# A change to a kernel

A Trainium2 kernel in raw Bass. Each change is traced through the code before it is run; then its result is given, and at the end why.

## The inputs

From the reference program:

~~~python
kernel_name = 'mk_adaln_ffn_d2_seqx_r4_870a35'
~~~

The reference program's inputs, by name, type and shape:

~~~text
x: float32 [4, 512, 512]
fside_BxSxS_0: float32 [4, 512, 512]
cond_512: float32 [4, 128]
L0_cond_w: float32 [512]
L0_cond_u: float32 [512]
L0_ffn_gate_w: float32 [16, 512]
L0_ffn_w1: float32 [16, 352, 512]
L0_ffn_w2: float32 [16, 512, 352]
L0_ffn_w3: float32 [16, 352, 512]
L0_ffn_sw1: float32 [704, 512]
L0_ffn_sw2: float32 [512, 704]
L0_ffn_sw3: float32 [704, 512]
L1_cond_w: float32 [512]
L1_cond_u: float32 [512]
L1_ffn_w1: float32 [2048, 512]
L1_ffn_b1: float32 [2048]
L1_ffn_ln_g: float32 [2048]
L1_ffn_ln_b: float32 [2048]
L1_ffn_w2: float32 [512, 2048]
L1_ffn_b2: float32 [512]
~~~

## The kernel

This version passes the check below. Parts that the changes do not touch are left out, as marked.

~~~python
from contextlib import ExitStack
import concourse.bass as bass
from concourse import mybir
P = 128
F32 = mybir.dt.float32
F32R = mybir.dt.float32r
BF16 = mybir.dt.bfloat16
F16 = mybir.dt.float16
I32 = mybir.dt.int32
ALU = mybir.AluOpType
ACT = mybir.ActivationFunctionType
AX_X = mybir.AxisListType.X
B, T, C = 4, 512, 512
CK = C // P
TT = T // P
NT = B * TT
E, TOPK = 16, 2
F = 352
FT = 3
SF = 704
SFT = 6
INNER = 2048
# ... lines 23 to 34 stand in the diff
    return bass.ds(i, n)
def f32(ap):
    return ap.bitcast(F32)
def build(nc, xT, kT, x, cond, wu, gate, sw13, sw2, w13, w2, wp, b1, lng, lnb, b2, out,
          xslots, yslots, yshared):
    with ExitStack() as ctx:
        base = nc.sbuf_base
        base += -base % 64
        top = [base]
        def region(nbytes):
            at = top[0]
            top[0] += nbytes + (-nbytes % 32)
            return at
        def at(name, shape, dt, offset):
            return nc.alloc_sbuf_tensor_at(name, shape, dt, offset=offset)
# ... lines 50 to 54 left out
        def place(offset, tensors):
            got = []
            for name, shape, dt in tensors:
                got.append(at(name, shape, dt, offset))
                offset += size(shape, dt) + (-size(shape, dt) % 64)
            return got, offset
# ... lines 61 to 67 left out
        weight = keep("weight", [P, TOPK, NT], F32)
        slot = keep("slot", [P, TOPK, NT], I32)
        block_expert = keep("block_expert", [1, NBLK + 1], I32)
        fresh = keep("fresh", [1, NBLK + 1], I32)
        turn_before = keep("turn_before", [1, NBLK + 1], I32)
        turn = keep("turn", [1, NBLK + 1], I32)
        unit_out = keep("unit_out", [P, B, CK], F32)
        unit_u = keep("unit_u", [P, B, CK], F32)
        wscale = keep("wscale", [P, 2], F32)
        winv = keep("winv", [P, 2, NPIECE], F32)
# ... lines 78 to 84 stand in the diff
        ratio = at("ratio", [P, B * CK, T], F32, Bx)
# ... lines 86 to 91 stand in the diff
        class Sems:
            def __init__(self, tag):
                self.tag, self.made = tag, {}
            def __getitem__(self, name):
                if name not in self.made:
                    self.made[name] = nc.alloc_semaphore(name=f"{self.tag}_{name}")
                return self.made[name]
        with ExitStack() as st:
# ... lines 100 to 106 left out
            def _(sp):
# ... lines 108 to 110 left out
            def _(pool):
# ... lines 112 to 117 left out
            def _(pe):
# ... lines 119 to 122 left out
            def _(act):
# ... lines 124 to 131 left out
            def _(dve):
# ... lines 133 to 146 left out
        NUNIT = CK * B
        def wkv(s, bufs, ps_d):
# ... lines 149 to 183 left out
            def mix_dve(dve, u):
# ... lines 185 to 189 left out
                wait(dve, s["mixed_ready"], u)
                for j in range(2):
                    dve.tensor_tensor_scan(fw[:, j], held, ev[:, p, j], 0.0,
                                           ALU.mult, ALU.add).then_inc(s["step"], 1)
                for j in range(2):
                    dve.tensor_tensor_scan(bw[:, j, ::-1], held, ev[:, p, j, ::-1], 0.0,
                                           ALU.mult, ALU.add).then_inc(s["step"], 1)
                dve.wait_ge(s["step"], steps * u + 4)
                dve.scalar_tensor_tensor(out=fw[:, :, 0:T - 1], in0=bw[:, :, 1:T], scalar=d, in1=fw[:, :, 0:T - 1],
                                         op0=ALU.mult, op1=ALU.add).then_inc(s["step"], 1)
                dve.wait_ge(s["uv_ready"], u + 1)
                dve.wait_ge(s["step"], steps * u + 5)
                dve.tensor_tensor(fw[:], fw[:], uv[:, p], ALU.add).then_inc(s["step"], 1)
# ... lines 203 to 209 left out
                wait(dve, s["mixed_read"], u - 1)
                wait(dve, s["x_lo"], u - 1)
# ... lines 212 to 218 stand in the diff
                ("k_in", [P, 2, T], F32), ("x_in", [P, 2, T], F32),
                ("ev", [P, 2, 2, T], F32),
# ... lines 221 to 224 left out
            ps_d = st.enter_context(nc.psum_tensor("ps_d", [P, B * CK], F32))
            load, load_k, prep_dve, prep_act, prep_pool, mix_dve = wkv(s, bufs, ps_d)
            mixed = bufs[-1]
            (s13h, s13l, s2h, s2l), _ = place(A, [
                ("s13h", [P, 2, CK, SF], F32R), ("s13l", [P, 2, CK, SF], F32R),
# ... lines 230 to 240 stand in the diff
                ("top", [P, NT], F32), ("cand", [P, NT, E], F32), ("chosen", [P, TOPK, NT, E], F32),
                ("rank", [P, NT, E], F32), ("many", [P, E, NT], F32), ("blocks", [P, E], F32),
                ("ends", [P, E], F32), ("first", [P, E], F32), ("slotf", [P, TOPK, NT], F32),
                ("count", [P, E], F32), ("past", [1, NBLK + 1, E], F32), ("owner", [1, NBLK + 1], F32),
                ("change", [1, NBLK + 1], F32), ("changes", [1, NBLK + 1], F32), ("wtotal", [P, 2], F32),
# ... lines 246 to 271 left out
            def _(sp):
# ... lines 273 to 276 left out
                for n, (src, _, _, rows, cols) in enumerate(pieces):
                    if n >= 4:
                        sp.wait_ge(s["piece_lo"], n - 3)
                    sp.dma_start(stage[0:rows, n % 4, 0:cols], src).then_inc(s[f"piece_in{n % 4}"], 16)
                    if n in (3, 7, 11):
                        load(sp, n // 4 + 2)
                sp.wait_ge(s["zero"], 1)
                def raw_loads(m0):
                    for m in (m0, m0 + 1):
                        wait(sp, s["abs_summed"], m - 1)
                        sp.dma_start(raw[:, m % 2], wp[m]).then_inc(s[f"raw_in{m % 2}"], 16)
                for b in range(1, B + 1):
                    for u in range(5 if b == 1 else CK * b + 3, min(CK * (b + 1) + 3, NUNIT)):
# ... lines 290 to 294 left out
                        if u == 5:
                            sp.wait_ge(s["piece_lo"], len(pieces))
# ... lines 297 to 304 stand in the diff
                        sp.dma_start(yshared[y], y_sb[:, t % 2]).then_inc(s[f"y_out{t % 2}"], 16)
            @block.gpsimd
            def _(pool):
# ... lines 308 to 316 left out
                def make_tables():
                    pool.wait_ge(s["mixed_ready"], NUNIT)
                    pool.memset(ones_b[:], 1.0).then_inc(s["tables"], 1)
                    pool.wait_ge(s["tables"], 1)
                    pool.affine_select(out=below[:], in_=ones_b[:], compare_op=ALU.is_gt, fill=0.0, base=0,
                                       pattern=[[1, P]], channel_multiplier=-1).then_inc(s["tables"], 1)
                    pool.iota(index16[:], pattern=[[1, E]], base=-E, channel_multiplier=0,
                              allow_small_or_imprecise_dtypes=True).then_inc(s["tables"], 1)
                    pool.iota(full[:], pattern=[[P, NT]], base=0, channel_multiplier=0,
                              allow_small_or_imprecise_dtypes=True).then_inc(s["tables"], 1)
                    pool.iota(block_no[:], pattern=[[1, NBLK + 1]], base=0, channel_multiplier=0,
# ... lines 328 to 337 stand in the diff
                for b in range(B + 1):
                    for c in range(CK):
                        if b < B:
                            x_lo(b, c)
                        if CK * b + c + 2 < NUNIT:
                            prep_pool(pool, CK * b + c + 2)
                        for n in range(cut[c], cut[c + 1]) if b == 0 else ():
                            _, hi, lo, rows, cols = pieces[n]
                            pool.wait_ge(s["piece_hi"], n + 1)
                            pool.tensor_tensor(lo, stage[0:rows, n % 4, 0:cols], f32(hi), ALU.subtract).then_inc(s["piece_lo"], 1)
                        if b == B - 1 and c == CK - 1:
                            make_tables()
# ... lines 350 to 362 stand in the diff
                    u = CK * b + c
                    act.wait_ge(s["mixed_ready"], u + 1)
                    wait(act, s["up_done"], SFT * (b - 1))
                    act.activation(xh[:, b % 2, c], mixed[:, c % 2], ACT.Copy).then_inc(s["x_hi"], 1)
                    act.wait_ge(s["turned"], u + 1)
                    if b == B - 1 and c == 0:
                        act.wait_ge(s["cleared"], 16 * -(-NBLK // CLEAR))
                    act.activation(tok[:, TT * b:TT * (b + 1), c * P:(c + 1) * P], ps_t[:], ACT.Copy).then_inc(s["tok_ready"], 1)
                def tanh(b, f):
# ... lines 372 to 374 left out
                    if f < 2:
                        wait(act, s[f"y_out{f}"], 16 * 2 * b)
                    act.activation(th[0:r, f % 2], ps_u[0:r, f % 2, 0], ACT.Tanh, scale=0.5).then_inc(s["tanh"], 1)
                def h_hi(b, f):
                    n = SFT * b + f
                    r = rows_of(f)
                    act.wait_ge(s["hidden"], n + 1)
                    wait(act, s["down_done"], TT * b)
                    act.activation(hh[0:r, f], hf[0:r, f % 2], ACT.Copy).then_inc(s["h_hi"], 1)
                def evict(b, t):
                    y = TT * b + t
                    act.wait_ge(s["down_done"], y + 1)
                    wait(act, s[f"y_out{t % 2}"], 16 * (2 * b + t // 2))
                    act.activation(y_sb[:, t % 2], ps_y[:], ACT.Copy).then_inc(s["y_evicted"], 1)
                def sum_abs(m):
                    act.wait_ge(s[f"raw_in{m % 2}"], 16 * (m // 2 + 1))
                    wait(act, s["abs_summed"], m)
# ... lines 392 to 394 left out
                for b in range(B + 1):
                    for c in range(CK):
# ... lines 397 to 405 left out
                        for n in range(cut[c], cut[c + 1]) if b == 0 else ():
                            _, hi, _, rows, cols = pieces[n]
# ... lines 408 to 423 left out
            def _(dve):
                def hidden(b, f):
                    n = SFT * b + f
                    r = rows_of(f)
                    dve.wait_ge(s["tanh"], n + 1)
                    dve.scalar_tensor_tensor(out=th[0:r, f % 2], in0=th[0:r, f % 2], scalar=1.0, in1=ps_u[0:r, f % 2, 0],
                                             op0=ALU.add, op1=ALU.mult).then_inc(s["silu"], 1)
                    dve.wait_ge(s["silu"], n + 1)
                    wait(dve, s["h_lo"], n - 1)
                    dve.scalar_tensor_tensor(out=hf[0:r, f % 2], in0=th[0:r, f % 2], scalar=0.5, in1=ps_u[0:r, f % 2, 1],
                                             op0=ALU.mult, op1=ALU.mult).then_inc(s["hidden"], 1)
# ... lines 435 to 443 left out
                def choose():
# ... lines 445 to 460 left out
                    dve.tensor_tensor(mask[:], chosen[:, 0], chosen[:, 1], ALU.add).then_inc(s["mask"], 1)
                def place_rows():
                    dve.wait_ge(s["ranked"], 1)
                    step(dve.tensor_copy(count[:], ps_l[:, 0:E]))
                    step(dve.tensor_tensor(many[:], count[:].unsqueeze(2).to_broadcast([P, E, NT]),
                                           full[:].unsqueeze(1).to_broadcast([P, E, NT]), ALU.is_gt))
                    step(dve.tensor_reduce(blocks[:], many[:], AX_X, ALU.add))
                    step(dve.tensor_tensor_scan(ends[:], ones[:, 0:E], blocks[:], 0.0, ALU.mult, ALU.add))
                    step(dve.tensor_tensor(first_[:], ends[:], blocks[:], ALU.subtract))
                    step(dve.tensor_scalar(first_[:], first_[:], float(P), None, ALU.mult))
                    step(dve.tensor_tensor(rank[:], ps_r, over_tiles(first_[:]), ALU.add))
                    for k in range(TOPK):
# ... lines 473 to 478 stand in the diff
                    step(dve.tensor_scalar(owner[:], owner[:], float(E - 1), None, ALU.min))
                    step(dve.tensor_copy(block_expert[:], owner[:]))
                    dve.memset(change[:, 0:1], 0.0).then_inc(s["change0"], 1)
                    step(dve.tensor_tensor(change[:, 1:], owner[:, 1:], owner[:, 0:NBLK], ALU.is_gt))
                    dve.wait_ge(s["change0"], 1)
                    step(dve.tensor_tensor_scan(changes[:], ones[0:1, 0:NBLK + 1], change[:], 0.0, ALU.mult, ALU.add))
# ... lines 485 to 513 left out
            def _(pe):
                def turn(b, c):
# ... lines 516 to 581 left out
        with ExitStack() as st:
            shared_out = [s["y_out0"], s["y_out1"]]
            s = Sems("e")
            NU, ND = CK, FT
            NG = NU + ND
            NROWS = 3
            PER = 3
            (wuh, wul, wdh, wdl), end = place(A, [
                ("wuh", [P, 2, CK, 2 * F], F32R), ("wul", [P, 2, CK, 2 * F], F32R),
# ... lines 591 to 597 stand in the diff
                ("ev1", [P, 2, T], F32),
                ("uv1", [P, 2, T], F32),
                ("fw1", [P, 2, T], F32), ("bw1", [P, 2, T], F32),
                ("piece0", [P, PIECE], F32)])
            assert end <= W, (end, W)
            (k_in, piece1), end = place(W + 32768, [("k_in1", [P, 2, T], F32), ("piece1", [P, PIECE], F32)])
# ... lines 604 to 610 left out
            ps_3 = st.enter_context(nc.psum_tensor("ps_3", [P, 2, 512], F32))
# ... lines 612 to 635 left out
            def is_first(i):
                return type(i) is int and i == 0
# ... lines 638 to 643 left out
            def when_fresh(eng, i, turns, load_):
                changed = eng.value_load(fresh[0:1, ds(i)], min_val=0, max_val=1)
                with eng.If(changed > 0):
                    load_(i, eng.value_load(turns[0:1, ds(i)], min_val=0, max_val=E - 1))
            @block.sync
            def _(sp):
                def weights(i, before):
                    e = sp.value_load(block_expert[0:1, ds(i)], min_val=0, max_val=E - 1)
                    for j in range(NU):
                        if not is_first(i):
                            sp.wait_ge(*lo_count(before, j))
                        sp.dma_start(rawu[:, j], w13[ds(e), j].rearrange("a p n -> p (a n)")).then_inc(s[f"wu_in{j}"], 16)
                    for j in range(ND):
                        if not is_first(i):
                            sp.wait_ge(s["pool_lo"], NG * before + NU + j + 1)
# ... lines 659 to 666 stand in the diff
                    sp.dma_start(k_in[:, p], k_units[ds(u)].rearrange("a p t -> p (a t)")).then_inc(s[f"k_in{p}"], 16)
                def piece_load(m, p, first):
                    if not first:
                        sp.wait_ge(s["ternary"], m - 1)
                    sp.dma_start(piece[p][:], wp[ds(m)].rearrange("a p n -> p (a n)")).then_inc(s[f"w_in{p}"], 16)
                def store(i, p):
                    sp.wait_ge(s["y_evicted"], i + 1)
# ... lines 674 to 681 stand in the diff
                        k_load(u + 1, (p + 1) % 2, False)
# ... lines 683 to 689 stand in the diff
                    k_load(p, p, True)
                    piece_load(p, p, True)
                when_fresh(sp, 1, turn_before, weights)
                every_block(sp, body)
                for i in range(NBLK - 3, NBLK):
                    store(i, i % 2)
                sp.wait_ge(s["y_out0"], 16 * ((NBLK + 1) // 2))
                sp.wait_ge(s["y_out1"], 16 * (NBLK // 2))
            @block.gpsimd
            def _(pool):
                def split(i, n):
                    for j in range(NU):
                        pool.wait_ge(s["wu_hi"], NU * n + j + 1)
                        pool.tensor_tensor(buffer(wul, n, j), rawu[:, j], f32(buffer(wuh, n, j)), ALU.subtract).then_inc(s["pool_lo"], 1)
                    for j in range(ND):
                        r = rows(j)
# ... lines 706 to 713 stand in the diff
                    act.wait_ge(s["clipped"], 2 * u + 1)
                    act.activation(ev[:, 1], ev[:, 1], ACT.Exp).then_inc(s["exped"], 1)
                    act.wait_ge(s["clipped"], 2 * u + 2)
                    act.activation(uv[:, 1], uv[:, 1], ACT.Exp).then_inc(s["exped"], 1)
                def a_hi(i, p, two_before):
                    act.wait_ge(s["x_turned"], i + 1)
# ... lines 720 to 722 left out
                def b_hi(i, p):
# ... lines 724 to 726 left out
                    act.activation(bh[:, p], ps_h[:, 0:FT], ACT.Copy).then_inc(s["b_hi"], 1)
                def evict(i, p):
# ... lines 729 to 731 left out
                    else:
                        act.wait_ge(shared_out[p], 16 * NT // 2)
                    act.activation(y_sb[:, p], ps_o[:], ACT.Copy).then_inc(s["y_evicted"], 1)
                def split_up(i, n):
                    for j in range(NU):
# ... lines 737 to 739 left out
                        act.activation(buffer(wuh, n, j), rawu[:, j], ACT.Copy).then_inc(s["wu_hi"], 1)
# ... lines 741 to 791 left out
                evict(NBLK - 1, (NBLK - 1) % 2)
            @block.vector
            def _(dve):
                def a_lo(i, p):
                    dve.wait_ge(s["a_hi"], i + 1)
                    dve.tensor_tensor(al[:, p], ps_x[:], f32(ah[:, p]), ALU.subtract).then_inc(s["a_lo"], 1)
# ... lines 798 to 811 stand in the diff
                    if not is_first(u):
                        dve.wait_ge(s["step"], STEPS * (u - 1) + 6)
                    dve.wait_ge(s[f"k_in{p}"], 8 * (u - p) + 16)
                    dve.tensor_scalar(ev[:, 1], k_in[:, p], 30.0, None, ALU.min).then_inc(s["clipped"], 1)
                    dve.tensor_scalar(uv[:, 1], k_in[:, p], u1[:, ds(u)], 30.0, ALU.add, ALU.min).then_inc(s["clipped"], 1)
                def scan(u, to, j, back):
                    d = ps_d[:, ds(u)].to_broadcast([P, T])
                    o, i_ = (to[:, j, ::-1], ev[:, j, ::-1]) if back else (to[:, j], ev[:, j])
                    dve.tensor_tensor_scan(o, d, i_, 0.0, ALU.mult, ALU.add).then_inc(s["step"], 1)
# ... lines 821 to 825 left out
                def early(u, p, part):
# ... lines 827 to 831 left out
                    if part == 1:
                        dve.wait_ge(s["step"], STEPS * u + 4)
                        dve.scalar_tensor_tensor(out=fw[:, :, 0:T - 1], in0=bw[:, :, 1:T], scalar=decay1[:, ds(u)],
                                                 in1=fw[:, :, 0:T - 1], op0=ALU.mult, op1=ALU.add).then_inc(s["step"], 1)
                        dve.wait_ge(s[f"w_in{p}"], 8 * (u - p) + 16)
                        dve.tensor_scalar(piece[p][:], piece[p][:], winv1[:, ds(u)], -1.0, ALU.mult, ALU.max).then_inc(s["scaled"], 1)
                    if part == 2:
                        dve.wait_ge(s["scaled"], u + 1)
                        dve.tensor_scalar(piece[p][:], piece[p][:], 1.0, ROUND, ALU.min, ALU.add).then_inc(s["rounded"], 1)
                        if type(u) is not int or u < NUNIT - 1:
                            clip(u + 1, 1 - p)
                def late(u, p, part):
# ... lines 844 to 850 left out
                    if part == 1:
# ... lines 852 to 855 left out
                        dve.tensor_tensor(fw[:], fw[:], uv[:], ALU.add).then_inc(s["step"], 1)
                        dve.wait_ge(s["step"], STEPS * u + 6)
                        dve.tensor_scalar(fw[:, 1], fw[:, 1], 1e-8, None, ALU.max).then_inc(s["step"], 1)
                    if part == 2:
                        dve.wait_ge(s["step"], STEPS * u + 7)
                        dve.reciprocal(fw[:, 1], fw[:, 1]).then_inc(s["step"], 1)
                def body(i, p, u, part, held, at):
                    pu = (p - part) % 2
# ... lines 864 to 870 stand in the diff
                dve.memset(hid[:, F:FT * P], 0.0).then_inc(s["up_done"], 1)
                dve.memset(hid[:, 0:F], 0.0).then_inc(s["down_done"], 1)
# ... lines 873 to 882 left out
            def _(pe):
                def turn_x(i, q, nth):
                    pe.wait_ge(s[f"rows_in{q}"], 16 * nth + 16)
# ... lines 886 to 889 left out
                    last.then_inc(s["x_turned"], 1)
                def turn_h(i):
                    pe.wait_ge(s["hidden"], i + 1)
# ... lines 893 to 938 left out
        with ExitStack() as st:
            s = Sems("f")
            RING, LEAD = 4, 5
            groups = [(t, t + 2) for t in range(0, NT, 2)]
            group_of = {t: g for g, v in enumerate(groups) for t in range(*v)}
            STATS = 6
            (x1, hid5, pre, lng_sb, hq), end = place(A, [
# ... lines 946 to 953 stand in the diff
            (out_sb, xqT, xq, ident_h, wh, half), end = place(W + 32768, [
                ("out_sb", [P, 2, C], F32), ("xqT", [P, 2, CK, P], BF16), ("xq", [P, C], F16),
                ("ident_h", [P, P], F16), ("wh", [P, 1], F32), ("half", [P, NT], F32)])
            assert end <= Y
            (acols, arow, junk1), end = place(Y, [
                ("acols", [P, RING, BR], F32R), ("arow", [BR, 2, P], F32R), ("junk1", [P, C], BF16)])
# ... lines 960 to 962 left out
            stats_, end = place(top[0], [(n, [P, NT], F32) for n in names])
# ... lines 964 to 966 left out
            braw = at("braw", [BR, INNER], F32, A + 4 * (NT * C + 2 * INNER))
            ps_i = st.enter_context(nc.psum_tensor("ps_i", [P, INNER], F32))
            ps_k = st.enter_context(nc.psum_tensor("ps_k", [P, IK // 2, P], F16))
            ps_z = st.enter_context(nc.psum_tensor("ps_z", [P, C], F32))
            ps_r = st.enter_context(nc.psum_tensor("ps_rt", [P, CK, P], F32))
            ps_m = st.enter_context(nc.psum_tensor("ps_m", [P, 512], F32))
# ... lines 973 to 983 stand in the diff
                for t in range(FIRST, LAST + 1):
# ... lines 985 to 1021 stand in the diff
                    pool.dma_start(x1[:, t], b2.to_broadcast([P, C]), accum_op=ALU.add).then_inc(s[f"b2_added{t % 2}"], 16)
                def step(t):
# ... lines 1024 to 1034 stand in the diff
                        pool.memset(half[:], -0.5).then_inc(s["filled"], 1)
                    if t == FIRST + 1:
                        pool.tensor_copy(ident_h[:], ident[:]).then_inc(s["filled"], 1)
                        pool.wait_ge(s["filled"], 4)
                    g = t + LEAD - 1
                    if there(g) and g % 2:
# ... lines 1041 to 1047 left out
            def _(act):
                def turned_half(t, h):
                    act.wait_ge(s["h_turned"], 2 * t + h + 1)
                    wait(act, s["down_done"], t)
                    n = IK // 2
                    act.activation(hqT[:, h * n:(h + 1) * n], ps_k[:], ACT.Copy, bias=-ROUND16).then_inc(s["hqT"], 1)
                def step(t):
                    if t == FIRST + 1:
                        act.wait_ge(s["b_in"], 48)
                        act.activation(brow[:], braw[:], ACT.Copy, scale=0.5).then_inc(s["brow"], 1)
                    if there(t):
                        p = t % 2
                        act.wait_ge(s["up_done"], t + 1)
                        wait(act, s["hq"], t - 1)
                        wait(act, s["sq"], 2 * t - 3)
                        act.activation(hid5[:, p], ps_i[:], ACT.Tanh, scale=col(halfalpha, t)).then_inc(s["tanh"], 1)
                    if there(t - 1):
                        act.wait_ge(s["normed"], t)
                        act.activation(junk[:, 1], hid5[:, (t - 1) % 2], ACT.Square, accum_out=col(hsum, t - 1)).then_inc(s["sq"], 1)
                        act.wait_ge(s["sq"], 2 * t - 1)
                        act.activation(col(ms2, t - 1), col(hsum, t - 1), ACT.Copy, bias=EPS, scale=1.0 / INNER).then_inc(s["sq"], 1)
                    if there(t):
                        act.wait_ge(s["silu2"], t + 1)
                        act.activation(hid5[:, p], pre[:], ACT.Gelu, scale=col(halfalpha, t), accum_out=col(gsum, t)).then_inc(s["mid"], 1)
                        act.wait_ge(s["mid"], 4 * t + 1)
                        act.activation(col(negmu, t), col(gsum, t), ACT.Copy, scale=-1.0 / INNER).then_inc(s["mid"], 1)
                        act.wait_ge(s["mid"], 4 * t + 2)
                        act.activation(junk[:, 0], hid5[:, p], ACT.Square, bias=col(negmu, t), accum_out=col(vsum, t)).then_inc(s["mid"], 1)
                        act.wait_ge(s["mid"], 4 * t + 3)
                        act.activation(col(msv, t), col(vsum, t), ACT.Copy, bias=EPS, scale=1.0 / INNER).then_inc(s["mid"], 1)
# ... lines 1078 to 1080 left out
                    if there(g):
                        act.wait_ge(s["z1"], 2 * g + 1)
                        wait(act, s["sq1"], g)
                        act.activation(junk1[:], z1[:, g % RING], ACT.Square, scale=0.5, accum_out=col(ssq, g)).then_inc(s["sq1"], 1)
# ... lines 1085 to 1088 left out
                    if there(t + 2):
                        act.wait_ge(s["stat"], STATS * group_of[t + 2] + 2)
# ... lines 1091 to 1097 stand in the diff
                        turned_half(t - 1, 1)
                    if there(t + 2):
                        act.wait_ge(s["x_turned"], t + 3)
                        wait(act, s["up_done"], t + 1)
                        act.activation(xqT[:, t % 2], ps_q, ACT.Copy, bias=-ROUND16).then_inc(s["xqT"], 1)
                        act.activation(arow[:, t % 2], ps_a, ACT.Copy).then_inc(s["xqT"], 1)
# ... lines 1104 to 1116 stand in the diff
                    wait(dve, s["xq"], t - RING + 1)
                    wait(dve, s["sq1"], t - RING + 1)
                    dve.scalar_tensor_tensor(out=z1[:, t % RING], in0=sig[:, t % 2], scalar=1.0,
                                             in1=ps_r[:].rearrange("p c n -> p (c n)"),
                                             op0=ALU.add, op1=ALU.mult).then_inc(s["z1"], 1)
                    dve.wait_ge(s["z1"], 2 * t + 1)
                    dve.tensor_reduce(col(amax1, t), z1[:, t % RING], AX_X, ALU.max, apply_absolute_value=True).then_inc(s["z1"], 1)
                def stats(g):
                    a, b = groups[g]
                    v, q = slice(a, b), slice(a % RING, a % RING + b - a)
                    dve.wait_ge(s["z1"], 2 * b)
# ... lines 1128 to 1138 left out
                    wait(dve, s["x_turned"], b - RING)
                    if g == 0:
                        dve.wait_ge(s["filled"], 4)
                    dve.tensor_copy(acols[:, q, 0:65:64], ia[:, v].unsqueeze(2).to_broadcast([P, b - a, 2])).then_inc(s["stat"], 1)
                    dve.wait_ge(s["stat"], STATS * g + 5)
                    dve.tensor_tensor(f32(acols[:, q, 32]), ia[:, v], f32(acols[:, q, 0]), ALU.subtract).then_inc(s["stat"], 1)
                def step(t):
                    p = t % 2
                    if t == FIRST:
                        dve.tensor_scalar(wh[:], wscale[:, 0:1], 0.25, None, ALU.mult).then_inc(s["wh"], 1)
                    if t == FIRST + 2:
                        dve.wait_ge(s["brow"], 1)
                        dve.scalar_tensor_tensor(out=brow[64:65], in0=braw[64:65], scalar=0.5, in1=f32(brow[64:65]),
                                                 op0=ALU.mult, op1=ALU.subtract).then_inc(s["brow_lo"], 1)
                    if there(t):
                        dve.wait_ge(s["tanh"], t + 1)
                        wait(dve, s["normed"], t)
                        wait(dve, s["mid"], 4 * t - 3)
                        dve.scalar_tensor_tensor(out=pre[:], in0=hid5[:, p], scalar=1.0, in1=ps_i[:],
                                                 op0=ALU.add, op1=ALU.mult).then_inc(s["silu2"], 1)
                    if there(t + LEAD - 1):
                        mix(t + LEAD - 1)
                    if there(t - 2):
                        o = t - 2
                        dve.wait_ge(s["down_done"], o + 1)
                        dve.wait_ge(s["beta"], o + 1)
                        dve.wait_ge(s[f"b2_added{p}"], 16 * (o // 2 + 1))
                        wait(dve, s[f"out{p}"], 16 * (o // 2))
                        dve.scalar_tensor_tensor(out=out_sb[:, p], in0=ps_z[:], scalar=col(beta, o), in1=x1[:, o],
                                                 op0=ALU.mult, op1=ALU.add).then_inc(s["out_ready"], 1)
                    if there(t):
                        if t == 0:
                            dve.wait_ge(s["rows_in"], 32)
# ... lines 1172 to 1183 stand in the diff
                        dve.scalar_tensor_tensor(out=hid5[:, p], in0=pre[:], scalar=col(rstd, t), in1=lnb_sb[:],
                                                 op0=ALU.mult, op1=ALU.add).then_inc(s["normed"], 1)
                        dve.wait_ge(s["normed"], t + 1)
                        dve.tensor_reduce(col(amax2, t), hid5[:, p], AX_X, ALU.max, apply_absolute_value=True).then_inc(s["tail"], 1)
                        dve.wait_ge(s["tail"], 3 * t + 1)
                        dve.tensor_scalar(col(m2, t), col(amax2, t), 1.0 / 127.0, TINY / 127.0, ALU.mult, ALU.max).then_inc(s["tail"], 1)
                        dve.wait_ge(s["tail"], 3 * t + 2)
                        dve.reciprocal(col(quant2, t), col(m2, t)).then_inc(s["tail"], 1)
                        dve.wait_ge(s["tail"], 3 * t + 3)
                        wait(dve, s["h_turned"], 2 * t)
                        dve.tensor_scalar(hq[:], hid5[:, p], col(quant2, t), ROUND16, ALU.mult, ALU.add).then_inc(s["hq"], 1)
# ... lines 1195 to 1199 left out
            def _(pe):
                def up(t):
                    pe.wait_ge(s["xqT"], 2 * t + 1)
                    wait(pe, s["silu2"], t)
# ... lines 1204 to 1252 left out
def laid_out(inputs):
# ... lines 1254 to 1258 left out
    def column(v):
# ... lines 1260 to 1289 left out
    args.append(nc.dram_tensor("xslots", (SLOTS, C), F32, kind="Internal").ap())
    args.append(nc.dram_tensor("yslots", (SLOTS, C), F32, kind="Internal").ap())
    args.append(nc.dram_tensor("yshared", (NT, P, C), F32, kind="Internal").ap())
# ... lines 1293 to 1295 left out
~~~

## The check

Each version is built for the chip and then run in the instruction-level simulator with its race detector on. The run must end, and the outputs must be finite and agree with the reference within bounds. A version can fail by a data race, a semaphore race, a deadlock, NaN or inf, wrong values, a read of memory that it has not written, or a refusal by the build. The simulator fills memory that was never written with NaN and refuses most reads of bytes that still belong to an earlier tile.

## Change 1, to the kernel above

~~~diff
--- before.py
+++ after.py
@@ -23,12 +23,14 @@
 IK = INNER // P
 NBLK = (B * T * TOPK + E * (P - 1)) // P
 SLOTS = NBLK * P
+ROW = C + 1
 PIECE = 1024
 NPIECE = C * INNER // P // PIECE
 NW = 2 * NPIECE
 ROUND = 12582912.0
 EPS = 1e-5
 ROUND16 = 1536.0
+HIDDEN = 0.5
 TINY = 1e-5 * EPS ** 0.5
 BR = P
 def ds(i, n=1):
@@ -78,7 +80,7 @@
         A = region(2 * 4 * (2 * CK * SF + SFT * C))
         Bx = region(2 * 2 * CK * T * 4)
         Ch = region(2 * SFT * T * 4)
-        D = region(NT * C * 4)
+        D = region(NT * ROW * 4)
         W = region(40960)
         Y = region(2 * C * 4)
         assert top[0] <= nc.sbuf_usable_end, (top[0], nc.sbuf_usable_end)
@@ -86,6 +88,7 @@
         wq = at("wq", [P, NW, PIECE], BF16, W)
         w1q, w2q = wq[:, 0:NPIECE], wq[:, NPIECE:NW]
         y_sb = at("y_sb", [P, 2, C], F32, Y)
+        xrows = nc.dram_tensor("xrows", (SLOTS, ROW), F32, kind="Internal").ap()
         def wait(eng, sem, value):
             if type(value) is not int or value > 0:
                 eng.wait_ge(sem, value)
@@ -212,7 +215,7 @@
                 dve.scalar_tensor_tensor(out=mixed[:, p], in0=fw[:, 0], scalar=unit_out[:, b, c:c + 1], in1=fw[:, 1],
                                          op0=ALU.mult, op1=ALU.mult).then_inc(s["mixed_ready"], 1)
             return load, load_k, prep_dve, prep_act, prep_pool, mix_dve
-        tok = at("tok", [P, NT, C], F32, D)
+        tok = at("tok", [P, NT, ROW], F32, D)
         with ExitStack() as st:
             s = Sems("m")
             bufs, _ = place(W, [
@@ -230,11 +233,12 @@
                 ("s2h", [P, SFT, C], F32R), ("s2l", [P, SFT, C], F32R)])
             (xh, xl), _ = place(Bx, [("xh", [P, 2, CK, T], F32R), ("xl", [P, 2, CK, T], F32R)])
             (hh, hl), _ = place(Ch, [("hh", [P, SFT, T], F32R), ("hl", [P, SFT, T], F32R)])
-            stage = at("stage", [P, 4, SF], F32, D + 8 * C * 4)
-            zero = at("zero", [P, C], F32, D + (NT - 1) * C * 4)
+            stage = at("stage", [P, 4, SF], F32, D + 8 * ROW * 4)
+            zero = at("zero", [P, ROW], F32, D + (NT - 2) * ROW * 4 + 8)
             CLEAR = 5
-            raw = at("raw", [P, 2, PIECE], F32, D + 2 * TT * C * 4)
-            junk2 = at("junk2", [P, PIECE], BF16, D + 3 * TT * C * 4)
+            HALF = NT // 2
+            raw = at("raw", [P, 2, PIECE], F32, D + 2 * TT * ROW * 4)
+            junk2 = at("junk2", [P, PIECE], BF16, D + 3 * TT * ROW * 4 + 16)
             tables, tend = place(W, [
                 ("below", [P, P], BF16), ("ones_b", [P, P], BF16), ("mask", [P, NT, E], BF16),
                 ("index16", [P, E], F32), ("full", [P, NT], F32), ("block_no", [1, NBLK + 1], F32),
@@ -297,8 +301,8 @@
                             raw_loads(0)
                         n = min(CLEAR, NBLK - CLEAR * (u - 5))
                         if n > 0:
-                            sp.dma_start(xslots.rearrange("(n p) c -> p n c", p=P)[:, CLEAR * (u - 5):CLEAR * (u - 5) + n],
-                                         zero[:].unsqueeze(1).to_broadcast([P, n, C])).then_inc(s["cleared"], 16)
+                            sp.dma_start(xrows.rearrange("(n p) c -> p n c", p=P)[:, CLEAR * (u - 5):CLEAR * (u - 5) + n],
+                                         zero[:].unsqueeze(1).to_broadcast([P, n, ROW])).then_inc(s["cleared"], 16)
                     for t in range(TT):
                         y = TT * (b - 1) + t
                         sp.wait_ge(s["y_evicted"], y + 1)
@@ -328,10 +332,16 @@
                               allow_small_or_imprecise_dtypes=True).then_inc(s["tables"], 1)
                 def scatter(n0, n1):
                     for n in range(n0, n1):
-                        t, k = n // TOPK, n % TOPK
+                        k, t = n // NT, n % NT
+                        h = t // HALF
+                        if k and t % HALF == 0:
+                            pool.wait_ge(s[f"scattered{h}"], 16 * HALF)
+                            pool.tensor_scalar(tok[:, t:t + HALF, C], weight[:, 1, t:t + HALF], HIDDEN, None,
+                                               ALU.mult).then_inc(s["column"], 1)
+                            pool.wait_ge(s["column"], 2 + h)
                         pool.indirect_dma_start(
-                            xslots, bass.IndirectOffsetOnAxis(ap=slot[:, k, t:t + 1], axis=0),
-                            tok[:, t], None).then_inc(s["scattered"], 16)
+                            xrows, bass.IndirectOffsetOnAxis(ap=slot[:, k, t:t + 1], axis=0),
+                            tok[:, t], None).then_inc(s[f"scattered{h}"], 16)
                 pool.memset(zero[:], 0.0).then_inc(s["zero"], 1)
                 prep_pool(pool, 0)
                 prep_pool(pool, 1)
@@ -350,13 +360,15 @@
                             pool.wait_ge(s["cleared"], 16 * -(-NBLK // CLEAR))
                             pool.wait_ge(s["tok_ready"], NUNIT)
                             pool.wait_ge(s["slots"], 1)
+                            pool.wait_ge(s["column"], 1)
                             scatter(0, 8)
                         for f in tiles_of(b, c):
                             h_lo(b - 1, f)
                             if b == B and f < SFT - 2:
                                 scatter(3 * f + 8, 3 * f + 11)
                 scatter(3 * (SFT - 2) + 8, NT * TOPK)
-                pool.wait_ge(s["scattered"], 16 * NT * TOPK)
+                for h in range(2):
+                    pool.wait_ge(s[f"scattered{h}"], 16 * HALF * TOPK)
             @block.scalar
             def _(act):
                 def x_hi(b, c):
@@ -473,6 +485,8 @@
                         step(dve.tensor_tensor(cand[:], chosen[:, k], rank[:], ALU.mult))
                         step(dve.tensor_reduce(slotf[:, k], cand[:], AX_X, ALU.add))
                     dve.tensor_copy(slot[:], slotf[:]).then_inc(s["slots"], 1)
+                    dve.wait_ge(s["tok_ready"], NUNIT)
+                    dve.tensor_scalar(tok[:, :, C], weight[:, 0], HIDDEN, None, ALU.mult).then_inc(s["column"], 1)
                     step(dve.tensor_tensor(past[:], ends[0:1].unsqueeze(1).to_broadcast([1, NBLK + 1, E]),
                                            block_no[:].unsqueeze(2).to_broadcast([1, NBLK + 1, E]), ALU.is_le))
                     step(dve.tensor_reduce(owner[:], past[:], AX_X, ALU.add))
@@ -591,7 +605,7 @@
                 ("wdh", [P, 2, FT, C], F32R), ("wdl", [P, 2, FT, C], F32R)])
             assert end <= Bx
             (rawu, rawd, rows_in, hid, ah, al, bh, ev, uv, fw, bw, piece0), end = place(Ch, [
-                ("rawu", [P, CK, 2 * F], F32), ("rawd", [P, FT, C], F32), ("rows_in", [P, NROWS, C], F32),
+                ("rawu", [P, CK, 2 * F], F32), ("rawd", [P, FT, C], F32), ("rows_in", [P, NROWS, ROW], F32),
                 ("hid", [P, FT * P], F32),
                 ("ah", [P, 2, CK, P], F32R), ("al", [P, 2, CK, P], F32R),
                 ("bh", [P, 2, FT, P], F32R),
@@ -659,8 +673,8 @@
                         sp.dma_start(rawd[0:rows(j), j], w2[ds(e), j * P:j * P + rows(j)].rearrange("a p n -> p (a n)")).then_inc(s[f"wd_in{j}"], 16)
                 def rows_load(i, q, first):
                     if not first:
-                        sp.wait_ge(s["x_turned"], i - NROWS + 1)
-                    sp.dma_start(rows_in[:, q], xslots[ds(i * P, P)]).then_inc(s[f"rows_in{q}"], 16)
+                        sp.wait_ge(s["hidden"], i - NROWS + 1)
+                    sp.dma_start(rows_in[:, q], xrows[ds(i * P, P)]).then_inc(s[f"rows_in{q}"], 16)
                 def k_load(u, p, first):
                     if not first:
                         sp.wait_ge(s["uv_ready"], u - 1)
@@ -674,8 +688,8 @@
                     sp.dma_start(yslots[ds(i * P, P)], y_sb[:, p]).then_inc(s[f"y_out{p}"], 16)
                 def body(i, p, u, part, held, at):
                     ahead = not (type(i) is int and i >= NBLK - 2)
-                    if not (type(i) is int and i >= NBLK - NROWS):
-                        rows_load(i + NROWS, part, False)
+                    if ahead:
+                        rows_load(i + 2, (part + 2) % NROWS, is_first(i))
                     if not (type(i) is int and i < 3):
                         store(i - 3, 1 - p)
                     if part == 0 and (type(u) is not int or 1 <= u < NUNIT - 1):
@@ -683,7 +697,7 @@
                         piece_load(u + 1, (p + 1) % 2, False)
                     if ahead:
                         when_fresh(sp, i + 2, turn_before, weights)
-                for q in range(NROWS):
+                for q in range(2):
                     rows_load(q, q, True)
                 weights(0, 0)
                 for p in range(2):
@@ -706,8 +720,13 @@
                         pool.wait_ge(s["wd_hi"], ND * n + j + 1)
                         pool.tensor_tensor(buffer(wdl, n, j)[0:r], rawd[0:r, j], f32(buffer(wdh, n, j)[0:r]), ALU.subtract).then_inc(s["pool_lo"], 1)
                 split(0, 0)
-                with pool.Fori(1, NBLK) as i:
+                with pool.Fori(1, NBLK // 3) as i:
                     when_fresh(pool, i, turn, split)
+                for b in range(B):
+                    pool.dma_start(yshared[TT * b:TT * (b + 1)], x[TT * b:TT * (b + 1)], accum_op=ALU.add).then_inc(s["x_added"], 16)
+                with pool.Fori(NBLK // 3, NBLK) as i:
+                    when_fresh(pool, i, turn, split)
+                pool.wait_ge(s["x_added"], 16 * B)
             @block.scalar
             def _(act):
                 def exps(u):
@@ -798,14 +817,14 @@
                 def b_lo(i, p):
                     dve.wait_ge(s["b_hi"], i + 1)
                     dve.tensor_tensor(bl[:, p], ps_h[:, 0:FT], f32(bh[:, p]), ALU.subtract).then_inc(s["b_lo"], 1)
-                def hidden(i, p):
+                def hidden(i, p, q):
                     dve.wait_ge(s["tanh"], i + 1)
                     dve.scalar_tensor_tensor(out=gatev[:], in0=gatev[:], scalar=1.0, in1=ps_1[:, p, 0:F],
                                              op0=ALU.add, op1=ALU.mult).then_inc(s["silu"], 1)
                     dve.wait_ge(s["silu"], i + 1)
                     if not is_first(i):
                         dve.wait_ge(s["h_turned"], i)
-                    dve.scalar_tensor_tensor(out=hid[:, 0:F], in0=gatev[:], scalar=0.5, in1=ps_3[:, p, 0:F],
+                    dve.scalar_tensor_tensor(out=hid[:, 0:F], in0=gatev[:], scalar=rows_in[:, q, C:ROW], in1=ps_3[:, p, 0:F],
                                              op0=ALU.mult, op1=ALU.mult).then_inc(s["hidden"], 1)
                 STEPS = 8
                 def clip(u, p):
@@ -864,7 +883,7 @@
                     if not is_last(i):
                         a_lo(i + 1, 1 - p)
                     early(u, pu, part)
-                    hidden(i, p)
+                    hidden(i, p, part)
                     if not is_first(i):
                         b_lo(i - 1, 1 - p)
                     late(u, pu, part)
@@ -946,8 +965,8 @@
                 ("x1", [P, NT, C], F32), ("hid5", [P, 2, INNER], F32), ("pre", [P, INNER], F32),
                 ("lng_sb", [P, INNER], F32), ("hq", [P, INNER], F16)])
             assert end <= Bx
-            (lnb_sb, ya, yb, z1, brow, hqT, junk, sig), end = place(Ch, [
-                ("lnb_sb", [P, INNER], F32), ("ya", [P, RING, C], F32), ("yb", [P, RING, C], F32),
+            (lnb_sb, z1, brow, hqT, junk, sig), end = place(Ch, [
+                ("lnb_sb", [P, INNER], F32),
                 ("z1", [P, RING, C], F32), ("brow", [BR, INNER], F32R), ("hqT", [P, IK, P], BF16),
                 ("junk", [P, 2, INNER], BF16), ("sig", [P, 2, C], F32)])
             assert end <= W
@@ -973,11 +992,9 @@
             ps_a = ps_m[:, 0:P]
             ps_q = ps_m[:, 2 * P:4 * P].bitcast(F16).rearrange("p (c n) -> p c n", c=CK)
             block = st.enter_context(nc.Block())
-            FIRST, LAST = -LEAD - 2, NT + 1
+            FIRST, LAST = -LEAD - 3, NT + 1
             def there(t):
                 return 0 <= t < NT
-            def nth(t):
-                return t // RING + 1
             def col(v, t):
                 return v[:, t:t + 1]
             def steps(step):
@@ -985,37 +1002,37 @@
                     step(t)
             @block.sync
             def _(sp):
-                def base(t):
-                    if t >= RING:
-                        sp.wait_ge(s["summed"], 2 * (t - RING + 1))
-                    sp.dma_start(x1[:, t], yshared[t]).then_inc(s[f"base_in{t % RING}"], 16)
+                def base(t, n):
+                    sp.dma_start(x1[:, t:t + n], yshared[t:t + n].rearrange("t p c -> p t c")).then_inc(s[f"base_in{t // RING}"], 16)
                 def store(t):
                     sp.wait_ge(s["out_ready"], t + 1)
                     sp.dma_start(out[t], out_sb[:, t % 2]).then_inc(s[f"out{t % 2}"], 16)
                 for t in range(RING):
-                    base(t)
+                    base(t, 1)
                 sp.dma_start(lng_sb[:], lng.to_broadcast([P, INNER])).then_inc(s["rows_in"], 16)
                 sp.dma_start(lnb_sb[:], lnb.to_broadcast([P, INNER])).then_inc(s["rows_in"], 16)
                 sp.wait_ge(s["filled"], 1)
                 for r in (0, 32, 64):
                     sp.dma_start(braw[r:r + 1], b1).then_inc(s["b_in"], 16)
+                for t in range(RING, NT, RING):
+                    base(t, RING)
                 for t in range(FIRST, LAST + 1):
                     if there(t - 2):
                         store(t - 2)
-                    if t + LEAD + RING >= RING and there(t + LEAD + RING):
-                        base(t + LEAD + RING)
                 for p in range(2):
                     sp.wait_ge(s[f"out{p}"], 16 * NT // 2)
             @block.gpsimd
             def _(pool):
-                def gather(t):
-                    p = t % RING
-                    wait(pool, s["summed"], 2 * (t - RING + 1))
-                    for k, dst in enumerate((ya, yb)):
-                        pool.indirect_dma_start(dst[:, p], None, yslots, bass.IndirectOffsetOnAxis(
-                            ap=slot[:, k, t:t + 1], axis=0)).then_inc(s[f"gathered{p}"], 16)
-                    pool.wait_ge(s[f"base_in{p}"], 16 * nth(t))
-                    pool.dma_start(x1[:, t], x[t], accum_op=ALU.add).then_inc(s[f"gathered{p}"], 16)
+                def gather(t, k):
+                    if k == 0:
+                        if t < RING or t % RING == 0:
+                            pool.wait_ge(s[f"base_in{t // RING}"], 16 * (t + 1 if t < RING else 1))
+                        wait(pool, s["gathered0"], 16 * t)
+                    else:
+                        pool.wait_ge(s["gathered0"], 16 * (t + 1))
+                        wait(pool, s["gathered1"], 16 * t)
+                    pool.indirect_dma_start(x1[:, t], None, yslots, bass.IndirectOffsetOnAxis(
+                        ap=slot[:, k, t:t + 1], axis=0), compute_op=ALU.add).then_inc(s[f"gathered{k}"], 16)
                 def add_b2(t):
                     pool.wait_ge(s["sigx"], t + 1)
                     wait(pool, s["out_ready"], t - 1)
@@ -1024,11 +1041,17 @@
                     if there(t - 1):
                         pool.wait_ge(s["sq"], 2 * t)
                         pool.tensor_tensor(col(r2, t - 1), col(ms2, t - 1), half[:, 0:1], ALU.pow).then_inc(s["r2"], 1)
+                        pool.wait_ge(s["r2"], t)
+                        pool.wait_ge(s["tail"], 3 * t - 1)
+                        pool.tensor_scalar(col(beta, t - 1), col(m2, t - 1), col(r2, t - 1), wscale[:, 1:2],
+                                           ALU.mult, ALU.mult).then_inc(s["beta"], 1)
                     if there(t):
                         pool.wait_ge(s["mid"], 4 * t + 4)
                         pool.tensor_tensor(col(rstd, t), col(msv, t), half[:, 0:1], ALU.pow).then_inc(s["rstd"], 1)
                     if there(t + LEAD + 2):
-                        gather(t + LEAD + 2)
+                        gather(t + LEAD + 2, 1)
+                    if there(t + LEAD + 3):
+                        gather(t + LEAD + 3, 0)
                     if t == FIRST:
                         pool.memset(braw[:], 0.0).then_inc(s["filled"], 1)
                         pool.memset(f32(acols[:]), 0.0).then_inc(s["filled"], 1)
@@ -1091,7 +1114,7 @@
                         wait(act, s["x_turned"], t + 2)
                         act.activation(xq[:], z1[:, (t + 2) % RING], ACT.Copy, bias=ROUND16, scale=col(quant1, t + 2)).then_inc(s["xq"], 1)
                     if there(t + LEAD):
-                        act.wait_ge(s["summed"], 2 * (t + LEAD) + 2)
+                        act.wait_ge(s["gathered1"], 16 * (t + LEAD + 1))
                         wait(act, s["z1"], 2 * (t + LEAD) - 3)
                         act.activation(sig[:, (t + LEAD) % 2], x1[:, t + LEAD], ACT.Tanh, scale=0.5).then_inc(s["sigx"], 1)
                     if there(t - 1):
@@ -1104,13 +1127,6 @@
                 steps(step)
             @block.vector
             def _(dve):
-                def combine(t):
-                    p = t % RING
-                    dve.wait_ge(s[f"gathered{p}"], 48 * nth(t))
-                    for k, rows_ in enumerate((ya, yb)):
-                        wait(dve, s["summed"], 2 * t + k)
-                        dve.scalar_tensor_tensor(out=x1[:, t], in0=rows_[:, p], scalar=weight[:, k, t:t + 1], in1=x1[:, t],
-                                                 op0=ALU.mult, op1=ALU.add).then_inc(s["summed"], 1)
                 def mix(t):
                     dve.wait_ge(s["sigx"], t + 1)
                     dve.wait_ge(s["ratio_turned"], t + 1)
@@ -1172,12 +1188,6 @@
                         dve.wait_ge(s["mid"], 4 * t + 2)
                         dve.scalar_tensor_tensor(out=pre[:], in0=hid5[:, p], scalar=col(negmu, t), in1=lng_sb[:],
                                                  op0=ALU.add, op1=ALU.mult).then_inc(s["centred"], 1)
-                    if there(t + LEAD):
-                        combine(t + LEAD)
-                    if there(t - 1):
-                        dve.wait_ge(s["r2"], t)
-                        dve.tensor_scalar(col(beta, t - 1), col(m2, t - 1), col(r2, t - 1), wscale[:, 1:2],
-                                          ALU.mult, ALU.mult).then_inc(s["beta"], 1)
                     if there(t):
                         dve.wait_ge(s["centred"], t + 1)
                         dve.wait_ge(s["rstd"], t + 1)
~~~

### Trace

1. Hunks in order.
 - Constants: ROW = 513, HIDDEN = 0.5.
 - Region D becomes NT*ROW*4, and a DRAM tensor `xrows` (SLOTS, ROW) appears.
 - `tok` widens to ROW; `stage`, `zero`, `raw` and `junk2` move inside D.
 - The clear DMA targets `xrows`.
 - `scatter` goes k-major, with semaphores `scattered0/1` and `column`; pool waits `column`, with final waits per half; dve fills `tok[:, :, C]`.
 - Phase e: `rows_in` widens, `rows_load` waits `hidden` and runs two blocks ahead, pool adds `x` into `yshared`, and `hidden` takes a pointer scalar.
 - Phase f: `ya`/`yb` go, FIRST moves, `nth` goes, base loads use `base_in{t // RING}`, gathers accumulate, beta moves to pool, act waits `gathered1`, `combine` goes.

2. Space. D grows from 32768 to 32832, 64 bytes. In phase e, Ch to W is 24576+32832 = 57408. The tensors add up as 11264+6144+6208+1536+4096+4096+3072+4*4096+4096 = 56896, which fits. Phase f only shrinks.

3. Layout in D. `stage` spans 16416..27680. `raw` spans 16416..24608, inside tiles 8 to 11 (16416..24624). `junk2` spans 24640..26688. `zero` spans 14*2052+8 = 28736..30788. Can `tok` overwrite `zero` while the clears read it? `zero` lies in tiles 14 and 15, batch 3, and act waits `cleared` 160 at b = 3, c = 0. The starts are multiples of 4. `raw` keeps its relation to batch 2. No new overlap.

4. Scatter. n = 0..15 is k = 0. At n = 16, t = 0, `scattered0 >= 128`: exactly eight DMAs have been issued on it, so the value is their full total. Pool then writes `tok[:, 0:8, C]` and waits `column` 2 (dve 1, pool 1). At n = 24 the same happens with `scattered1` and `column` 3. The last waits are 256 each, sixteen DMAs each. The k = 0 column comes from dve after `tok_ready` 16, and pool waits `column` 1 before the first scatter. Could the dve wait for `tok_ready` close a cycle? It depends on act and on PE turns, and dve has already waited `ranked` by then; most of the PE order is left out, and no printed line makes a turn depend on `slots`. The writes to `weight` are in omitted lines too.

5. Weight arithmetic. `xrows[.., 512]` holds 0.5*w, or 0 in cleared slots. `hidden` becomes (tanh+1)*g * 0.5w * up, linear through the down product, so `yslots` is already weighted and removing `combine` matches. The scalar is [P,1] F32 in SBUF, legal on VectorE.

6. Row loads. Prologue loads 0 and 1; block 0 loads row 2 into q = 2 without a wait (first use); block 1 loads row 3 into q = 0 after `hidden >= 1`; block 44 loads row 46 after `hidden >= 44`. `hidden` of block i-3 is the last reader of that slot, since it follows the turn through tanh and a_hi. Deadlock? Row n needs hidden(n-3). `a_lo` reads all of the single `ps_x`, and a_lo(n-1) stands in dve body n-2, after hidden(n-3); the turn of n already had to follow that. No added cycle.

7. `yshared` accumulate in phase e. Phase m prints no final wait on `y_out`; `shared_out` is waited by act in its early evicts. Pool issues the accumulate after Fori(1, 15). Is it ordered behind the shared stores? Each fresh block in that range makes pool wait `wu_hi`, posted by act; a turn after blocks 0 and 1 are evicted carries both `shared_out` waits. With about 256 rows per expert, some block up to 14 is fresh, so the order exists for ordinary inputs. `x_added` 64 is waited before phase f.

8. Phase f, pool. gather(t, 0) waits `gathered0 >= 16*t`, so only one is in flight on that semaphore; gather(t, 1) waits `gathered0 >= 16*(t+1)` and `gathered1 >= 16*t`. The accumulates into `x1[:, t]` are therefore ordered, and act reads after `gathered1 >= 16*(t+LEAD+1)`. Beta for t-1 waits `r2 >= t` and `tail >= 3*t-1` = 3(t-1)+2, the m2 write. At FIRST = -8, gather(0, 0) precedes the memset of `braw`; it needs only `base_in0`, issued by sync before its `filled` wait, so no cycle.

9. Phase f, base loads. Sync runs `for t in range(RING): base(t, 1)` with nothing between them, and each ends in `.then_inc(s[f"base_in{t // RING}"], 16)`. For t = 0, 1, 2, 3 the index is 0, so four DMAs are in flight on `base_in0`, total 64. The old text used `t % RING`, one semaphore for each. The groups at 4, 8 and 12 have one DMA each on `base_in1..3` and are clean.

10. The waits on them: `pool.wait_ge(s[f"base_in{t // RING}"], 16 * (t + 1 if t < RING else 1))`, so 16 at t = 0, 32 at t = 1, 48 at t = 2, 64 at t = 3. Does `base_in0 >= 16` mean base(0) has landed? The Trainium skill's DMA page says that a DMA's engines finish independently, each posting its own +1, that completion is not FIFO per issuing engine, and that two DMAs in flight sharing one semaphore let a wait pass on the later one's early increments. So 16 can be made of increments of base(0) to base(3) in any mix. Does another line order them? Sync has no wait between the four, and pool's `wait(pool, s["gathered0"], 16 * t)` is empty at t = 0. Nothing closes it.

11. Consequence. gather(0, 0) may read and write `x1[:, 0]` while base(0) is still writing it. The deciding feature is the wait itself: 16, 32 and 48 are intermediate values of a count fed by four unordered DMAs. Only 64 is sound. The neighbouring code keeps one DMA in flight per semaphore for `wu_in{j}`, `rows_in{q}`, and the serialising wait on `gathered0`.

12. Ranking. The `base_in0` wait is ambiguous on every schedule, because all four loads are issued together at the start of phase f. The `yshared` order of step 7 is weaker but has a path. The earlier hunks close on their printed lines. The forecast is a semaphore race at pool's first wait on `base_in0`, with the data race on `x1[:, 0]` as its other face.

Verdict before the run: it fails with a semaphore race (chance of passing: 20 in 100).

### Result

The version was refused by the build.

~~~text
AssertionError: dma_start(accum_op=add): each DMA descriptor would accumulate 16384 source elements, over the DGE compute engine's limit of 2048 (NEURON_ISA_TPB_DMA_MAX_CCE_ELEMENT); on TRN2 such a descriptor aborts, hangs or returns wrong sums. Pass max_dma_last_dim=8192 (bytes) or smaller to split the rows.
  line 1303, in kernel: build(nc, *args)
  line 712, in build: @block.gpsimd
  line 726, in _: pool.dma_start(yshared[TT * b:TT * (b + 1)], x[TT * b:TT * (b + 1)], accum_op=ALU.add).then_inc(s["x_added"], 16)
~~~

## Trying a fix

The message says that each descriptor of `dma_start(accum_op=add)` would accumulate 16384 elements, over the limit of 2048. The named line, added to pool in phase e, covers `yshared[TT * b:TT * (b + 1)]`, whole contiguous tiles: 4 * 128 * 512 = 262144 elements, and over 16 engines that is 16384 in one run each. A repair has to cut those runs to 2048 F32 elements, or 8192 bytes, at this one call; the printed `add_b2` and indirect gathers work on rows of `C` = 512. Separately, steps 9 to 11 found partial waits on `base_in0`, a second fault that the refusal hid. Its four loads are issued together, so every first-group gather has to wait for the full 64.

~~~diff
--- before.py
+++ after.py
@@ -724,5 +724,6 @@
                     when_fresh(pool, i, turn, split)
                 for b in range(B):
-                    pool.dma_start(yshared[TT * b:TT * (b + 1)], x[TT * b:TT * (b + 1)], accum_op=ALU.add).then_inc(s["x_added"], 16)
+                    pool.dma_start(yshared[TT * b:TT * (b + 1)], x[TT * b:TT * (b + 1)], accum_op=ALU.add,
+                                   max_dma_last_dim=8192).then_inc(s["x_added"], 16)
                 with pool.Fori(NBLK // 3, NBLK) as i:
                     when_fresh(pool, i, turn, split)
@@ -1027,5 +1028,5 @@
                     if k == 0:
                         if t < RING or t % RING == 0:
-                            pool.wait_ge(s[f"base_in{t // RING}"], 16 * (t + 1 if t < RING else 1))
+                            pool.wait_ge(s[f"base_in{t // RING}"], 16 * (RING if t < RING else 1))
                         wait(pool, s["gathered0"], 16 * t)
                     else:
~~~

Pieces of 8192 bytes hold exactly 2048 F32 elements, which meets the limit, and the DMA still adds the same disjoint tiles with a total of 64 on `x_added`. The wait for 64 on `base_in0` takes the full count of four loads that sync issues without waiting, so it brings no cycle. The remaining risk is the order of the phase e accumulate behind the `y_out` stores, and faults in the left-out lines. Chance of passing: 69 in 100.

The patched version passed the check.

The run confirms that the split row is accepted and that the combined patch passes; it was not run on a chip. The descriptor edit cures the fault and keeps the transfer whole. No run tested the `base_in0` edit alone. "Every first-group gather has to wait for the full 64" overstates it: one semaphore per load in `base` would also do, with each gather waiting only for its own load.

## Why change 1 failed

The rule that decides the case is a bound on how many elements one accumulating descriptor may carry. The message states it, and the Trainium skill's DMA page gives the same CCE maximum for trn2. The bound applies to the run that each descriptor carries after adjacent dims merge and the merged run is split, not to the row length `C`.

Before the change, `pool.dma_start(x1[:, t], x[t], accum_op=ALU.add)` was protected by its SBUF side, where each partition holds a row of only 512 elements.

On a chip. The build refuses this version, so no program exists and nothing reaches a chip.

The trace in hindsight. Step 7 went wrong. It took up "`yshared` accumulate in phase e" and asked only what orders it behind the shared stores. The shape of the transfer was assumed legal: its contiguous elements were never counted against the descriptor limit. The printed `yshared` shape and `TT` = 4 would have shown the danger. Step 12's claim that "the earlier hunks close on their printed lines" is therefore false. Its forecast of a semaphore race was also not the failure that came: the build refused the kernel before any wait ran.

Steps 9 to 11 name a second fault, which no run has shown: the build refused the kernel before it could appear, and the patched version already waits for the full 64 on `base_in0`. Their reasoning agrees with the rule on DMAs that share a semaphore. The byte sums of steps 2 and 3 recount correctly.

To carry over. When an accumulating DMA is added or its shape or memory side changes, work out the contiguous run on both sides after adjacent dims merge and after the sixteen-way split. Compare it with the 2048-element limit before studying its order.
